# A change to a kernel

A Trainium2 kernel in Tile. Each change is traced through the code before it is run; then its result is given, and at the end why.

## The inputs

From the reference program:

~~~python
kernel_name = 'mk_prb_d1_jaxref_r8_73d949'
_drawn_inputs = setup_inputs
def setup_inputs(seed: int=0):
    np.random.seed(seed)
    _w = jnp.asarray
    def _L0_attn_setup():
        import jax, jax.numpy as jnp
        import numpy as np
        from math import sqrt
        ROPE_BASE = 6000.0
        def _rope_tables(seq_len, rope_dim, dtype):
            inv_freq = 1.0 / ROPE_BASE ** (jnp.arange(0, rope_dim, 2, dtype=jnp.float32) / rope_dim)
            t = jnp.arange(seq_len, dtype=jnp.float32)
            freqs = jnp.outer(t, inv_freq)
            emb = jnp.concatenate([freqs, freqs], axis=-1)
            return (jnp.cos(emb).astype(dtype), jnp.sin(emb).astype(dtype))
        def _rotate_half(x):
            x1, x2 = jnp.split(x, 2, axis=-1)
            return jnp.concatenate([-x2, x1], axis=-1)
        key = jax.random.key(seed)
        k1, k2, k3 = jax.random.split(key, 3)
        B, S, D = (2, 256, 128)
        H, DK = (16, 64)
        x = jax.random.normal(k1, (B, S, D), dtype=jnp.float32)
        W_qkv = jax.random.normal(k2, (3, H, DK, D), dtype=jnp.float32) * 0.02
        W_o = jax.random.normal(k3, (D, H * DK), dtype=jnp.float32) * 0.02
        return {'x': x, 'W_qkv': W_qkv, 'W_o': W_o}
    _L0_attn_in = _L0_attn_setup()
    def _L0_ffn_setup():
        import jax, jax.numpy as jnp
        import numpy as np
        TOP_K = 2
        key = jax.random.key(seed)
        ks = jax.random.split(key, 5)
        B, T, D, F, E = (2, 256, 128, 512, 8)
        x = jax.random.normal(ks[0], (B, T, D), dtype=jnp.float32)
        router_w = jax.random.normal(ks[1], (D, E + 1), dtype=jnp.float32) * 0.02
        router_b = jax.random.normal(ks[2], (E + 1,), dtype=jnp.float32) * 0.02
        w1 = jax.random.normal(ks[3], (E, D, F), dtype=jnp.float32) * 0.02
        w2 = jax.random.normal(ks[4], (E, F, D), dtype=jnp.float32) * 0.02
        return {'x': x, 'router_w': router_w, 'router_b': router_b, 'w1': w1, 'w2': w2}
    _L0_ffn_in = _L0_ffn_setup()
    _d = {'L0_attn_x': _L0_attn_in['x'], 'L0_attn_W_qkv': _L0_attn_in['W_qkv'], 'L0_attn_W_o': _L0_attn_in['W_o'], 'L0_ffn_router_w': _L0_ffn_in['router_w'], 'L0_ffn_router_b': _L0_ffn_in['router_b'], 'L0_ffn_w1': _L0_ffn_in['w1'], 'L0_ffn_w2': _L0_ffn_in['w2']}
    _x0 = _d['L0_attn_x']
    _d['L0_attn_x'] = jax.random.normal(jax.random.fold_in(jax.random.key(seed), 1), (32, 256, 128), dtype=_x0.dtype)
    del _x0
    return _d
def setup_inputs(seed=0):
    import zlib
    import numpy as np
    out = dict(_drawn_inputs(seed))
    spreads = {}
    factors = {'L0_ffn_router_b': 4.64,
     'L0_ffn_w1': 5.693,
     'L0_ffn_w2': 5.602,
     'L0_attn_W_qkv': 2.808,
     'L0_attn_W_o': 2.831}
    for name, (base, spread) in spreads.items():
        noise = np.random.default_rng([zlib.crc32(name.encode()), seed]).standard_normal(out[name].shape)
        drawn = base * np.exp(spread * noise) if base else spread * noise
        out[name] = jnp.asarray(drawn.astype(out[name].dtype))
    for name, factor in factors.items():
        out[name] = (out[name] * factor).astype(out[name].dtype)
    return out
~~~

## The kernel

This version passes the check below.

~~~python
import math
from contextlib import ExitStack
import numpy as np
import concourse.bass as bass
import concourse.tile as tile
from concourse import mybir
from concourse.masks import make_identity
from concourse._compat import with_exitstack
F32 = mybir.dt.float32
F32R = mybir.dt.float32r
BF16 = mybir.dt.bfloat16
I32 = mybir.dt.int32
U32 = mybir.dt.uint32
AF = mybir.ActivationFunctionType
ALU = mybir.AluOpType
AX = mybir.AxisListType
PSUM = bass.MemoryType.PSUM
DRAM = bass.MemoryType.DRAM
P = 128
SEQ = 256
D = 128
H = 16
DK = 64
FF = 512
E = 8
E1 = 9
GT = 512
BLK = 512
BIG = 1.0e30
ROPE_BASE = 6000.0
def n_blocks(ntok):
    return 2 * ntok // BLK + E
@with_exitstack
def tile_attention_moe(
    ctx: ExitStack,
    tc: tile.TileContext,
    x: bass.AP,
    wqk: bass.AP,
    wv: bass.AP,
    wo: bass.AP,
    rw: bass.AP,
    rb: bass.AP,
    w1: bass.AP,
    w2: bass.AP,
    rope: bass.AP,
    mask: bass.AP,
    tri: bass.AP,
    iota: bass.AP,
    out: bass.AP,
):
    nc = tc.nc
    NB_, S_, D_ = x.shape
    NTOK = NB_ * S_
    NT = NTOK // P
    NG = NTOK // GT
    NBLK = n_blocks(NTOK)
    NSLOT = NBLK * BLK
    NJ = NTOK // BLK
    xf = x.rearrange("b s d -> (b s) d")
    of = out.rearrange("b s d -> (b s) d")
    def grp(ap, g):
        return ap[g * GT : (g + 1) * GT, :].rearrange("(n p) d -> p n d", p=P)
    dram = ctx.enter_context(tc.tile_pool(name="dram", bufs=1, space=DRAM))
    dr3 = ctx.enter_context(tc.tile_pool(name="dr3", bufs=3, space=DRAM))
    cp = ctx.enter_context(tc.tile_pool(name="cp", bufs=1))
    p1 = ctx.enter_context(tc.tile_pool(name="p1", bufs=1))
    p2 = ctx.enter_context(tc.tile_pool(name="p2", bufs=2))
    p3 = ctx.enter_context(tc.tile_pool(name="p3", bufs=3))
    p4 = ctx.enter_context(tc.tile_pool(name="p4", bufs=4))
    psA = ctx.enter_context(tc.tile_pool(name="psA", bufs=2, space=PSUM))
    psS = ctx.enter_context(tc.tile_pool(name="psS", bufs=2, space=PSUM))
    psT = ctx.enter_context(tc.tile_pool(name="psT", bufs=2, space=PSUM))
    psO = ctx.enter_context(tc.tile_pool(name="psO", bufs=1, space=PSUM))
    psY = ctx.enter_context(tc.tile_pool(name="psY", bufs=1, space=PSUM))
    xnd = dram.tile([NTOK, D], F32, name="xnd")
    xnt = dram.tile([NG, P, 2, GT], F32, name="xnt")
    accd = dram.tile([NTOK, D], F32, name="accd")
    xg = dram.tile([NSLOT + NTOK, D], F32, name="xg")
    yg = dram.tile([NSLOT + P, D], F32, name="yg")
    wsc = dram.tile([E * P, 4 * FF], F32, name="wsc")
    ident = cp.tile([P, P], F32, name="ident")
    make_identity(nc, ident)
    rope_sb = cp.tile([P, 2, SEQ], F32, name="rope_sb")
    nc.sync.dma_start(rope_sb, rope)
    mask_sb = cp.tile([P, 384], F32, name="mask_sb")
    nc.sync.dma_start(mask_sb, mask)
    eps = cp.tile([P, 1], F32, name="eps")
    nc.vector.memset(eps, 1e-5)
    cosb = rope_sb[:, 0:1, :].to_broadcast([P, 2, SEQ])
    sinb = rope_sb[:, 1:2, :].to_broadcast([P, 2, SEQ])
    def split(hi, lo, src):
        nc.scalar.copy(hi, src)
        nc.vector.tensor_tensor(out=lo, in0=src, in1=hi.bitcast(F32), op=ALU.subtract)
    def mm3(ps, ah, al, bh, bl, first=True, last=True):
        nc.tensor.matmul(ps, ah, bh, start=first, stop=False)
        nc.tensor.matmul(ps, ah, bl, start=False, stop=False)
        nc.tensor.matmul(ps, al, bh, start=False, stop=last)
    NQK = 2 * 2 * 4 * P
    wqk_h = cp.tile([P, NQK], F32R, name="wqk_h")
    wqk_l = cp.tile([P, NQK], F32R, name="wqk_l")
    wv_h = cp.tile([P, H * DK], F32R, name="wv_h")
    wv_l = cp.tile([P, H * DK], F32R, name="wv_l")
    wo_h = cp.tile([P, 8, P], F32R, name="wo_h")
    wo_l = cp.tile([P, 8, P], F32R, name="wo_l")
    rw_h = cp.tile([P, 16], F32R, name="rw_h")
    rw_l = cp.tile([P, 16], F32R, name="rw_l")
    def load_split(hi, lo, src, n):
        for c in range(0, n, 512):
            m = min(512, n - c)
            t = p2.tile([P, 512], F32, tag="hg", name="wtmp")
            nc.sync.dma_start(t[:, :m], src[:, c : c + m])
            split(hi[:, c : c + m], lo[:, c : c + m], t[:, :m])
    rwt = cp.tile([P, 16], F32, name="rwt")
    nc.vector.memset(rwt, 0.0)
    nc.sync.dma_start(rwt[:, :E1], rw)
    split(rw_h, rw_l, rwt)
    load_split(wqk_h, wqk_l, wqk, NQK)
    load_split(wv_h, wv_l, wv, H * DK)
    load_split(wo_h.rearrange("p a b -> p (a b)"), wo_l.rearrange("p a b -> p (a b)"), wo, H * DK)
    rbb = cp.tile([P, E1], F32, name="rbb")
    nc.sync.dma_start(rbb, rb.partition_broadcast(P))
    tri_sb = cp.tile([P, P], BF16, name="tri_sb")
    ones_sb = cp.tile([P, P], BF16, name="ones_sb")
    trit = p2.tile([P, P], F32, tag="trit", name="trit", bufs=1)
    nc.sync.dma_start(trit, tri)
    nc.vector.tensor_copy(tri_sb, trit)
    nc.vector.memset(ones_sb, 1.0)
    NIO = iota.shape[1]
    iota_sb = cp.tile([P, NIO], F32, name="iota_sb")
    nc.sync.dma_start(iota_sb, iota)
    io_e = iota_sb[:, 0:E1]
    io_blk = iota_sb[:, 16 : 16 + NBLK]
    io_thr = iota_sb[:, 16 + NBLK : 16 + NBLK + NJ]
    io_p = iota_sb[:, NIO - 1 : NIO]
    io_tri = iota_sb[:, NIO - 65 : NIO - 1]
    mean = cp.tile([P, NT], F32, name="mean")
    rstd = cp.tile([P, NT], F32, name="rstd")
    def stats(g0, g1):
        n = (g1 - g0) * 4
        mv = p1.tile([P, NT, 2], F32, tag="mv", name="mv")
        for g in range(g0, g1):
            xt = p3.tile([P, 4, D], F32, tag="xt", name="xt")
            nc.sync.dma_start(xt, grp(xf, g))
            for i in range(4):
                bs = p4.tile([P, 6], F32, tag="bs", name="bs")
                nc.vector.bn_stats(out=bs, in_=xt[:, i, :])
                nc.vector.bn_aggr(out=mv[:, g * 4 + i, :], in_=bs)
        sl = slice(g0 * 4, g1 * 4)
        nc.vector.tensor_copy(mean[:, sl], mv[:, sl, 0])
        sd = p1.tile([P, NT], F32, tag="sd", name="sd")
        nc.scalar.activation(sd[:, sl], mv[:, sl, 1], AF.Sqrt, bias=eps)
        nc.vector.reciprocal(rstd[:, sl], sd[:, sl])
    lg = cp.tile([P, NT, E1], F32, name="lg")
    def norm(g):
        xt = p3.tile([P, 4, D], F32, tag="xt", name="xt")
        nc.sync.dma_start(xt, grp(xf, g))
        xn = p2.tile([P, 4, D], F32, tag="xn", name="xn")
        for i in range(4):
            t = g * 4 + i
            nc.vector.tensor_scalar(
                out=xn[:, i, :], in0=xt[:, i, :], scalar1=mean[:, t : t + 1], scalar2=rstd[:, t : t + 1],
                op0=ALU.subtract, op1=ALU.mult,
            )
        nc.sync.dma_start(grp(xnd, g), xn)
        ps = psA.tile([P, GT], F32, tag="psA", name="ps_xt")
        for i in range(4):
            nc.tensor.transpose(ps[:, i * P : (i + 1) * P], xn[:, i, :], ident)
        hl = p2.tile([P, 2, GT], F32R, tag="xhl", name="xhl")
        split(hl[:, 0, :], hl[:, 1, :], ps)
        nc.sync.dma_start(xnt[g], hl.bitcast(F32))
        pl = psA.tile([P, 4, 128], F32, tag="psA", name="ps_lg")
        for i in range(4):
            mm3(pl[:, i, 0:16], hl[:, 0, i * P : (i + 1) * P], hl[:, 1, i * P : (i + 1) * P], rw_h, rw_l)
        nc.vector.tensor_tensor(
            out=lg[:, g * 4 : g * 4 + 4, :], in0=pl[:, :, 0:E1],
            in1=rbb.unsqueeze(1).to_broadcast([P, 4, E1]), op=ALU.add,
        )
    def proj_steps(g, hq):
        st = {}
        def load():
            hl = p2.tile([P, 2, GT], F32R, tag="xhl2", name="xhl2")
            nc.sync.dma_start(hl.bitcast(F32), xnt[g])
            st["hl"] = hl
            st["dq"] = dr3.tile([8, DK, 2, GT], F32, tag="dq", name="dq")
            st["r1"] = p2.tile([P, 2, GT], F32, tag="r1", name="r1")
            st["r2"] = p2.tile([P, 2, GT], F32, tag="r2", name="r2")
            st["n"] = p1.tile([P, 2, 2, GT], F32, tag="nn", name="nn")
        def wcols(q, k):
            c = ((q * 2 + hq) * 4 + k) * P
            return wqk_h[:, c : c + P], wqk_l[:, c : c + P]
        def rot(q):
            hl = st["hl"]
            xs = []
            for k in range(2):
                wh, wl = wcols(q, k)
                ps = psA.tile([P, 2, SEQ], F32, tag="psA", name="ps_x")
                mm3(ps, wh, wl, hl[:, 0, :], hl[:, 1, :])
                a = p2.tile([P, 2, SEQ], F32, tag=f"ma{k}", name="ma", bufs=1)
                b = p2.tile([P, 2, SEQ], F32, tag=f"mb{k}", name="mb", bufs=1)
                nc.vector.tensor_tensor(out=a, in0=ps, in1=cosb, op=ALU.mult)
                nc.vector.tensor_tensor(out=b, in0=ps, in1=sinb, op=ALU.mult)
                xs.append((a, b))
            (x1c, x1s), (x2c, x2s) = xs
            v = lambda t: t[:, q, :].rearrange("p (a b) -> p a b", a=2)
            nc.gpsimd.tensor_tensor(out=v(st["r1"]), in0=x1c, in1=x2s, op=ALU.subtract)
            nc.gpsimd.tensor_tensor(out=v(st["r2"]), in0=x2c, in1=x1s, op=ALU.add)
        def keep(q):
            hl = st["hl"]
            for k in range(2):
                wh, wl = wcols(q, 2 + k)
                ps = psA.tile([P, GT], F32, tag="psA", name="ps_n")
                mm3(ps, wh, wl, hl[:, 0, :], hl[:, 1, :])
                nc.scalar.copy(st["n"][:, k, q, :], ps)
        def bounce():
            dq = st["dq"]
            f = lambda t: t.rearrange("p a b -> p (a b)")
            dv = dq.rearrange("h r a b -> h r (a b)")
            nc.sync.dma_start(dv[:, 0:16, :], f(st["r1"]))
            nc.sync.dma_start(dv[:, 16:32, :], f(st["r2"]))
            for k in range(2):
                nc.sync.dma_start(dv[4 * k : 4 * k + 4, 32:64, :], f(st["n"][:, k]))
            qk = p2.tile([P, 4, 2, GT], F32, tag="qk", name="qk")
            src = dq.rearrange("(j w) r a b -> (w r) j a b", w=2)
            for j in range(4):
                nc.sync.dma_start(qk[:, j], src[:, j])
            st["qk"] = qk
            st["v"] = p2.tile([P, 4, 8 * DK], F32, tag="v", name="v")
        def val(i):
            hl = st["hl"]
            ps = psA.tile([P, 8 * DK], F32, tag="psA", name="ps_v")
            c = slice(hq * 8 * DK, (hq + 1) * 8 * DK)
            t = slice(i * P, (i + 1) * P)
            mm3(ps, hl[:, 0, t], hl[:, 1, t], wv_h[:, c], wv_l[:, c])
            nc.scalar.copy(st["v"][:, i, :], ps)
        steps = [
            lambda: (load(), rot(0)), lambda: rot(1), lambda: keep(0), lambda: (keep(1), bounce()),
            lambda: val(0), lambda: val(1), lambda: val(2), lambda: val(3),
        ]
        return st, steps
    ysum = {}
    def attn_steps(g, hq, st):
        def pair(j, b):
            qk, v = st["qk"], st["v"]
            if b == 0:
                st["o"] = psO.tile([P, GT], F32, tag="psO", name="ps_o")
            po = st["o"]
            t0 = b * SEQ
            s = [psS.tile([P, 384], F32, tag="psS", name="ps_s") for _ in range(2)]
            for c in range(2):
                for w in range(2):
                    r = slice(w * DK, (w + 1) * DK)
                    o = s[w][:, 0:P] if c == 0 else s[w][:, P:384]
                    nc.tensor.matmul(
                        o, qk[r, j, 0, t0 + c * P : t0 + (c + 1) * P], qk[r, j, 1, t0 : t0 + (c + 1) * P],
                        start=True, stop=True,
                    )
            nm = p4.tile([P, 4], F32, tag="nm", name="nm")
            sm = p4.tile([P, 4], F32, tag="sm", name="sm")
            rs = p4.tile([P, 4], F32, tag="rs", name="rs")
            pr = []
            for w in range(2):
                e = p4.tile([P, 384], F32, tag="pr", name="pr")
                pr.append(e)
                for c in range(2):
                    q = slice(0, P) if c == 0 else slice(P, 384)
                    k = slice(2 * w + c, 2 * w + c + 1)
                    nc.vector.tensor_tensor_reduce(
                        out=s[w][:, q], in0=s[w][:, q], in1=mask_sb[:, q], scale=-0.125, scalar=3.0e38,
                        op0=ALU.add, op1=ALU.min, accum_out=nm[:, k],
                    )
                    nc.scalar.activation(e[:, q], s[w][:, q], AF.Exp, bias=nm[:, k], scale=-1.0, accum_out=sm[:, k])
            nc.vector.reciprocal(rs, sm)
            for w in range(2):
                e = pr[w]
                for c in range(2):
                    q = slice(0, P) if c == 0 else slice(P, 384)
                    nc.vector.tensor_scalar(
                        out=e[:, q], in0=e[:, q], scalar1=rs[:, 2 * w + c : 2 * w + c + 1], scalar2=None, op0=ALU.mult
                    )
                pt = psT.tile([P, 384], F32, tag="psT", name="ps_t")
                for c in range(3):
                    nc.tensor.transpose(pt[:, c * P : (c + 1) * P], e[:, c * P : (c + 1) * P], ident)
                et = p3.tile([P, 384], F32, tag="et", name="et")
                nc.scalar.copy(et, pt)
                oo = po[w * DK : (w + 1) * DK, t0 : t0 + SEQ]
                hc = (2 * j + w) * DK
                nc.tensor.matmul(oo, v[:, 2 * b, hc : hc + DK], et[:, 0:SEQ], start=True, stop=False)
                nc.tensor.matmul(oo[:, P:], v[:, 2 * b + 1, hc : hc + DK], et[:, SEQ:], start=False, stop=True)
        def mix(j):
            po = st["o"]
            oh = p2.tile([P, GT], F32R, tag="oh", name="oh")
            ol = p2.tile([P, GT], F32R, tag="ol", name="ol")
            split(oh, ol, po)
            c = hq * 4 + j
            if c == 0:
                ysum[g] = psY.tile([P, GT], F32, tag="psY", name="ps_y")
            mm3(ysum[g], wo_h[:, c, :], wo_l[:, c, :], oh, ol, first=c == 0, last=c == 7)
            if c == 7:
                finish(g)
        steps = []
        for j in range(4):
            steps.append(lambda j=j: pair(j, 0))
            steps.append(lambda j=j: (pair(j, 1), mix(j)))
        return steps
    def finish(g):
        ys = p2.tile([P, GT], F32, tag="ys", name="ys")
        nc.scalar.copy(ys, ysum[g])
        ps = psA.tile([P, 4, P], F32, tag="psA", name="ps_at")
        for i in range(4):
            nc.tensor.transpose(ps[:, i, :], ys[:, i * P : (i + 1) * P], ident)
        xt = p3.tile([P, 4, D], F32, tag="xt", name="xt")
        nc.sync.dma_start(xt, grp(xf, g))
        nc.vector.tensor_tensor(out=xt, in0=xt, in1=ps, op=ALU.add)
        nc.sync.dma_start(grp(accd, g), xt)
    gate = cp.tile([P, NT, 2], F32, name="gate")
    gid = cp.tile([P, NT], F32, name="gid")
    slot = cp.tile([P, 2, NT], I32, name="slot")
    gslot = cp.tile([P, 2, NT], I32, name="gslot")
    bidx = cp.tile([P, NBLK], I32, name="bidx")
    def zero_fill():
        z = p1.tile([P, D], F32, tag="zz", name="zz")
        nc.vector.memset(z, 0.0)
        n = NSLOT // P
        for i in range(0, n, 8):
            nc.gpsimd.dma_start(xg[i * P : (i + 8) * P, :].rearrange("(n p) d -> p n d", p=P), z.unsqueeze(1).to_broadcast([P, 8, D]))
        nc.gpsimd.dma_start(yg[NSLOT:, :], z)
    def expert_weights():
        for e in range(E):
            t = p2.tile([P, 2, FF], F32, tag="wt", name="ewt")
            nc.sync.dma_start(t[:, 0, :], w1[e])
            nc.sync.dma_start(t[:, 1, :], w2[e])
            hl = p2.tile([P, 2, 2, FF], F32R, tag="wt", name="ehl")
            split(hl[:, 0], hl[:, 1], t)
            nc.sync.dma_start(wsc[e * P : (e + 1) * P, :], hl.bitcast(F32).rearrange("p a b c -> p (a b c)"))
    def route():
        B3 = [P, NT, E1]
        n3 = NT * E1
        big = [p2.tile([P, 4 * FF], F32, tag="wt", name="r_big") for _ in range(2)]
        view = lambda k, i: big[k][:, i * n3 : (i + 1) * n3].rearrange("p (a b) -> p a b", b=E1)
        mx = p1.tile([P, NT], F32, tag="r_a", name="r_a")
        nc.vector.tensor_reduce(out=mx, in_=lg, axis=AX.X, op=ALU.max)
        pb = view(0, 0)
        nc.vector.tensor_tensor(out=pb, in0=lg, in1=mx.unsqueeze(2).to_broadcast(B3), op=ALU.subtract)
        nc.scalar.activation(pb, pb, AF.Exp)
        sm = p1.tile([P, NT], F32, tag="r_a", name="r_s")
        nc.vector.tensor_reduce(out=sm, in_=pb, axis=AX.X, op=ALU.add)
        nc.vector.reciprocal(sm, sm)
        nc.vector.tensor_tensor(out=pb, in0=pb, in1=sm.unsqueeze(2).to_broadcast(B3), op=ALU.mult)
        tv = p2.tile([P, NT, 8], F32, tag="xb", name="r_tv")
        ti = p2.tile([P, NT, 8], U32, tag="hg", name="r_ti")
        for t in range(NT):
            nc.vector.max(out=tv[:, t, :], in_=pb[:, t, :])
            nc.vector.max_index(out=ti[:, t, :], in_max=tv[:, t, :], in_values=pb[:, t, :])
        nc.vector.tensor_copy(gate, tv[:, :, 0:2])
        ix = p1.tile([P, 2, NT], F32, tag="r_ix", name="r_ix")
        for c in range(2):
            nc.vector.tensor_copy(ix[:, c, :], ti[:, :, c])
        oh = [view(0, 1), view(0, 2)]
        for c in range(2):
            nc.vector.tensor_tensor(
                out=oh[c], in0=ix[:, c, :].unsqueeze(2).to_broadcast(B3),
                in1=io_e.unsqueeze(1).to_broadcast(B3), op=ALU.is_equal,
            )
        t0 = p1.tile([P, NT], F32, tag="r_a", name="r_t0")
        nc.vector.tensor_tensor(out=gid, in0=oh[0][:, :, E], in1=gate[:, :, 0], op=ALU.mult)
        nc.vector.tensor_tensor(out=t0, in0=oh[1][:, :, E], in1=gate[:, :, 1], op=ALU.mult)
        nc.vector.tensor_tensor(out=gid, in0=gid, in1=t0, op=ALU.add)
        m = p1.tile(B3, BF16, tag="r_m", name="r_m")
        nc.vector.tensor_tensor(out=m, in0=oh[0], in1=oh[1], op=ALU.add)
        pre = view(1, 0)
        tot = pb
        HT = min(32, NT)
        for dst, lhs in ((pre, tri_sb), (tot, ones_sb)):
            for a in range(0, NT, HT):
                ps = psA.tile([P, HT, E1], F32, tag="psA", name="ps_r")
                nc.tensor.matmul(ps, lhs, m[:, a : a + HT, :], start=True, stop=True)
                nc.vector.tensor_copy(dst[:, a : a + HT, :], ps)
        cum = [view(1, 1), view(1, 2)]
        cur, k, i = tot, 1, 0
        while k < NT:
            nxt = cum[i]
            nc.vector.tensor_copy(nxt[:, 0:k, :], cur[:, 0:k, :])
            nc.vector.tensor_tensor(out=nxt[:, k:, :], in0=cur[:, k:, :], in1=cur[:, : NT - k, :], op=ALU.add)
            cur, k, i = nxt, 2 * k, 1 - i
        nc.vector.tensor_tensor(out=pre, in0=pre, in1=cur, op=ALU.add)
        nc.vector.tensor_tensor(out=pre, in0=pre, in1=tot, op=ALU.subtract)
        cnt = cur[:, NT - 1, 0:E]
        cmp_ = p1.tile([P, E, NJ], F32, tag="r_cmp", name="r_cmp")
        nc.vector.tensor_tensor(
            out=cmp_, in0=cnt.unsqueeze(2).to_broadcast([P, E, NJ]),
            in1=io_thr.unsqueeze(1).to_broadcast([P, E, NJ]), op=ALU.is_gt,
        )
        nb = p1.tile([P, E], F32, tag="r_nb", name="r_nb")
        nc.vector.tensor_reduce(out=nb, in_=cmp_, axis=AX.X, op=ALU.add)
        c2 = p1.tile([P, E, E], F32, tag="r_c2", name="r_c2")
        nc.vector.tensor_tensor(
            out=c2, in0=nb.unsqueeze(1).to_broadcast([P, E, E]),
            in1=io_tri.rearrange("p (a b) -> p a b", a=E), op=ALU.mult,
        )
        beg = p1.tile([P, E], F32, tag="r_beg", name="r_beg")
        end = p1.tile([P, E], F32, tag="r_end", name="r_end")
        nc.vector.tensor_reduce(out=beg, in_=c2, axis=AX.X, op=ALU.add)
        nc.vector.tensor_tensor(out=end, in0=beg, in1=nb, op=ALU.add)
        base = p1.tile([P, E1], F32, tag="r_base", name="r_base")
        nc.vector.memset(base, float(NSLOT))
        nc.vector.tensor_scalar(out=base[:, 0:E], in0=beg, scalar1=float(BLK), scalar2=None, op0=ALU.mult)
        nc.vector.tensor_tensor(out=pre, in0=pre, in1=base.unsqueeze(1).to_broadcast(B3), op=ALU.add)
        for c in range(2):
            nc.vector.tensor_tensor(out=oh[c], in0=oh[c], in1=pre, op=ALU.mult)
            nc.vector.tensor_reduce(out=t0, in_=oh[c], axis=AX.X, op=ALU.add)
            nc.vector.tensor_copy(slot[:, c, :], t0)
            nc.vector.tensor_scalar(out=t0, in0=t0, scalar1=float(NSLOT), scalar2=None, op0=ALU.min)
            nc.vector.tensor_copy(gslot[:, c, :], t0)
        be = big[0][:, 3 * n3 : 3 * n3 + NBLK * E].rearrange("p (a b) -> p a b", b=E)
        nc.vector.tensor_tensor(
            out=be, in0=io_blk.unsqueeze(2).to_broadcast([P, NBLK, E]),
            in1=end.unsqueeze(1).to_broadcast([P, NBLK, E]), op=ALU.is_ge,
        )
        ej = p1.tile([P, NBLK], F32, tag="r_ej", name="r_ej")
        nc.vector.tensor_reduce(out=ej, in_=be, axis=AX.X, op=ALU.add)
        nc.vector.tensor_scalar(out=ej, in0=ej, scalar1=float(E - 1), scalar2=float(P), op0=ALU.min, op1=ALU.mult)
        nc.vector.tensor_scalar(out=ej, in0=ej, scalar1=io_p, scalar2=None, op0=ALU.add)
        nc.vector.tensor_copy(bidx, ej)
    def scatter(g):
        xn = p2.tile([P, 4, D], F32, tag="xn", name="xn")
        nc.sync.dma_start(xn, grp(xnd, g))
        for i in range(4):
            for c in range(2):
                t = g * 4 + i
                nc.gpsimd.indirect_dma_start(
                    out=xg[:, :], out_offset=bass.IndirectOffsetOnAxis(ap=slot[:, c, t : t + 1], axis=0),
                    in_=xn[:, i, :], in_offset=None,
                )
    def block(j):
        wt = p2.tile([P, 2, 2, FF], F32R, tag="wt", name="wt")
        nc.gpsimd.indirect_dma_start(
            out=wt.bitcast(F32).rearrange("p a b c -> p (a b c)"), out_offset=None, in_=wsc[:, :],
            in_offset=bass.IndirectOffsetOnAxis(ap=bidx[:, j : j + 1], axis=0),
        )
        xb = p2.tile([P, 4, D], F32, tag="xb", name="xb")
        rows = slice(j * BLK, (j + 1) * BLK)
        nc.sync.dma_start(xb, xg[rows, :].rearrange("(n p) d -> p n d", p=P))
        ps = psT.tile([P, BLK], F32, tag="psT", name="ps_xb")
        for i in range(4):
            nc.tensor.transpose(ps[:, i * P : (i + 1) * P], xb[:, i, :], ident)
        hl = p2.tile([P, 2, BLK], F32R, tag="xhl", name="xbl")
        split(hl[:, 0], hl[:, 1], ps)
        py = psY.tile([P, BLK], F32, tag="psY", name="ps_my")
        for f in range(4):
            fc = slice(f * P, (f + 1) * P)
            ph = psA.tile([P, BLK], F32, tag="psA", name="ps_h")
            mm3(ph, wt[:, 0, 0, fc], wt[:, 1, 0, fc], hl[:, 0, :], hl[:, 1, :])
            hg = p2.tile([P, BLK], F32, tag="hg", name="hg")
            nc.scalar.activation(hg, ph, AF.Gelu)
            hh = p2.tile([P, 2, BLK], F32R, tag="hh", name="hh")
            nc.vector.tensor_copy(hh[:, 0], hg)
            nc.vector.tensor_tensor(out=hh[:, 1], in0=hg, in1=hh[:, 0].bitcast(F32), op=ALU.subtract)
            mm3(py, wt[:, 0, 1, fc], wt[:, 1, 1, fc], hh[:, 0], hh[:, 1], first=f == 0, last=f == 3)
        ys = p2.tile([P, BLK], F32, tag="ys", name="mys")
        nc.scalar.copy(ys, py)
        pt = psT.tile([P, 4, P], F32, tag="psT", name="ps_yt")
        for i in range(4):
            nc.tensor.transpose(pt[:, i, :], ys[:, i * P : (i + 1) * P], ident)
        yt = p2.tile([P, 4, D], F32, tag="oh", name="yt")
        nc.scalar.copy(yt, pt)
        nc.sync.dma_start(yg[rows, :].rearrange("(n p) d -> p n d", p=P), yt)
    def combine(g):
        xn = p2.tile([P, 4, D], F32, tag="xn", name="xn")
        nc.sync.dma_start(xn, grp(xnd, g))
        ac = p3.tile([P, 4, D], F32, tag="xt", name="xt")
        nc.sync.dma_start(ac, grp(accd, g))
        yy = [p2.tile([P, 4, D], F32, tag=("xb", "hg")[c], name="yy") for c in range(2)]
        for i in range(4):
            t = g * 4 + i
            for c in range(2):
                nc.gpsimd.indirect_dma_start(
                    out=yy[c][:, i, :], out_offset=None, in_=yg[:, :],
                    in_offset=bass.IndirectOffsetOnAxis(ap=gslot[:, c, t : t + 1], axis=0),
                )
        for i in range(4):
            t = g * 4 + i
            for src, gt in ((xn, gid[:, t : t + 1]), (yy[0], gate[:, t, 0:1]), (yy[1], gate[:, t, 1:2])):
                nc.vector.scalar_tensor_tensor(
                    out=ac[:, i, :], in0=src[:, i, :], scalar=gt, in1=ac[:, i, :], op0=ALU.mult, op1=ALU.add
                )
        nc.sync.dma_start(grp(of, g), ac)
    stats(0, 1)
    norm(0)
    if NG > 1:
        stats(1, NG)
    units = [(g, hq) for g in range(NG) for hq in range(2)]
    zero_fill()
    st, steps = proj_steps(*units[0])
    for s in steps:
        s()
    expert_weights()
    extra = [lambda g=g: norm(g) for g in range(1, NG)]
    per = max(1, -(-len(extra) // max(1, (NG - 1))))
    extra += [route] + [lambda g=g: scatter(g) for g in range(NG)]
    mid = NG
    for u, (g, hq) in enumerate(units):
        if u == mid:
            while extra:
                extra.pop(0)()
            for j in range(NBLK):
                block(j)
            extra = [lambda g=g: combine(g) for g in range(NG)]
            done = 0
        for _ in range(2):
            if extra and (u < mid or done < g):
                extra.pop(0)()
                if u >= mid:
                    done += 1
        a = attn_steps(g, hq, st)
        nst, nsteps = ({}, [])
        if u + 1 < len(units):
            nst, nsteps = proj_steps(*units[u + 1])
        for i in range(8):
            a[i]()
            if i < len(nsteps):
                nsteps[i]()
        st = nst
    for f in extra:
        f()
_INS = ["x", "wqk", "wv", "wo", "rw", "rb", "w1", "w2", "rope", "mask", "tri", "iota"]
def constants(ntok):
    inv = (1.0 / np.float32(ROPE_BASE) ** (np.arange(0, 32, 2, dtype=np.float32) / np.float32(32))).astype(np.float32)
    ang = np.outer(np.arange(SEQ, dtype=np.float32), inv).astype(np.float32)
    rope = np.stack([np.cos(ang), np.sin(ang)]).astype(np.float32)
    rope = np.ascontiguousarray(np.tile(rope.transpose(2, 0, 1), (8, 1, 1)))
    dm = np.triu(np.full((P, P), -BIG, np.float32), 1)
    mask = np.concatenate([dm, np.zeros((P, P), np.float32), dm], axis=1)
    tri = np.triu(np.ones((P, P), np.float32), 1)
    nblk, nj = n_blocks(ntok), ntok // BLK
    row = np.zeros(16 + nblk + nj + 65, np.float32)
    row[:E1] = np.arange(E1)
    row[16 : 16 + nblk] = np.arange(nblk)
    row[16 + nblk : 16 + nblk + nj] = np.arange(nj) * BLK
    row[16 + nblk + nj : -1] = np.tril(np.ones((E, E), np.float32), -1).ravel()
    iota = np.tile(row, (P, 1)).astype(np.float32)
    iota[:, -1] = np.arange(P)
    return {"rope": rope, "mask": mask, "tri": tri, "iota": iota}
def layout(L0_attn_x, L0_attn_W_qkv, L0_attn_W_o, L0_ffn_router_w, L0_ffn_router_b, L0_ffn_w1, L0_ffn_w2):
    w = np.asarray(L0_attn_W_qkv)
    qk = w[:2].reshape(2, 2, 8, DK, D)
    parts = [qk[:, :, :, 0:16], qk[:, :, :, 16:32], qk[:, :, 0:4, 32:64], qk[:, :, 4:8, 32:64]]
    qk = np.stack([p.reshape(2, 2, P, D) for p in parts], axis=2)
    wqk = qk.reshape(2 * 2 * 4 * P, D).T
    wv = w[2].reshape(H * DK, D).T
    wo = np.asarray(L0_attn_W_o).T.reshape(8, P, D).transpose(1, 0, 2).reshape(P, 8 * D)
    w2 = np.asarray(L0_ffn_w2).reshape(E, 4, P, D).transpose(0, 2, 1, 3).reshape(E, P, 4 * D)
    d = {
        "x": L0_attn_x, "wqk": wqk, "wv": wv, "wo": wo, "rw": L0_ffn_router_w, "rb": L0_ffn_router_b,
        "w1": L0_ffn_w1, "w2": w2,
    }
    d = {k: np.ascontiguousarray(v) for k, v in d.items()}
    d.update(constants(L0_attn_x.shape[0] * L0_attn_x.shape[1]))
    return d
def kernel(**inputs):
    import concourse.bacc as bacc
    from concourse.bass_utils import run_bass_kernel_spmd
    data = layout(**inputs)
    nc = bacc.Bacc("TRN2", target_bir_lowering=False, num_devices=1)
    arrays, args = {}, []
    for name in _INS:
        a = data[name]
        arrays[f"in_{name}"] = a
        args.append(nc.dram_tensor(f"in_{name}", a.shape, mybir.dt.from_np(a.dtype), kind="ExternalInput").ap())
    shape = data["x"].shape
    args.append(nc.dram_tensor("out_0", shape, F32, kind="ExternalOutput").ap())
    with tile.TileContext(nc) as tc:
        tile_attention_moe(tc, *args)
    r = run_bass_kernel_spmd(nc, [arrays], core_ids=[0])
    return r.results[0]["out_0"]
~~~

## The check

Each version is built for the chip and then run in the instruction-level simulator with its race detector on. The run must end, and the outputs must be finite and agree with the reference within bounds. A version can fail by a data race, a semaphore race, a deadlock, NaN or inf, wrong values, a read of memory that it has not written, or a refusal by the build. The simulator fills memory that was never written with NaN and refuses most reads of bytes that still belong to an earlier tile. Tile gives a tile its slot at its first write; tiles of one tag take their slots in the order in which the code first writes them, while other ready work may be reordered; a deadlock over slots is found when the kernel is built. The race detector takes semaphore waits and drains, with what follows from them, as order. Queue order serves between TensorE's matmuls and transposes, except in the row-tile case below; on another engine it does not order a compute instruction's write after an earlier compute instruction's read, whatever the distance. It also counts as data races, when nothing orders them, two engines on one PSUM bank and 32-partition quadrant, reads included; two matmuls from different row tiles of one tiling mode into one bank and quadrant; and two Pool instructions in which different Q7 cores both read or both write the same 16 partitions, the cores being counted from each operand's start partition. A wait on an engine's compute instruction covers its earlier compute instructions. Most reads of SBUF or PSUM bytes last written under another tensor's name are refused, padding included.

## Change 1, to the kernel above

~~~diff
--- before.py
+++ after.py
@@ -67,6 +67,7 @@
     p2 = ctx.enter_context(tc.tile_pool(name="p2", bufs=2))
     p3 = ctx.enter_context(tc.tile_pool(name="p3", bufs=3))
     p4 = ctx.enter_context(tc.tile_pool(name="p4", bufs=4))
+    p6 = ctx.enter_context(tc.tile_pool(name="p6", bufs=6))
     psA = ctx.enter_context(tc.tile_pool(name="psA", bufs=2, space=PSUM))
     psS = ctx.enter_context(tc.tile_pool(name="psS", bufs=2, space=PSUM))
     psT = ctx.enter_context(tc.tile_pool(name="psT", bufs=2, space=PSUM))
@@ -219,10 +220,10 @@
             nc.sync.dma_start(dv[:, 16:32, :], f(st["r2"]))
             for k in range(2):
                 nc.sync.dma_start(dv[4 * k : 4 * k + 4, 32:64, :], f(st["n"][:, k]))
-            qk = p2.tile([P, 4, 2, GT], F32, tag="qk", name="qk")
+            qk = [p6.tile([P, 2, GT], F32, tag="qk", name="qk") for _ in range(4)]
             src = dq.rearrange("(j w) r a b -> (w r) j a b", w=2)
             for j in range(4):
-                nc.sync.dma_start(qk[:, j], src[:, j])
+                nc.sync.dma_start(qk[j], src[:, j])
             st["qk"] = qk
             st["v"] = p2.tile([P, 4, 8 * DK], F32, tag="v", name="v")
         def val(i):
@@ -238,70 +239,71 @@
         ]
         return st, steps
     ysum = {}
-    def attn_steps(g, hq, st):
-        def pair(j, b):
-            qk, v = st["qk"], st["v"]
-            if b == 0:
-                st["o"] = psO.tile([P, GT], F32, tag="psO", name="ps_o")
-            po = st["o"]
-            t0 = b * SEQ
-            s = [psS.tile([P, 384], F32, tag="psS", name="ps_s") for _ in range(2)]
+    class Step:
+        pass
+    def scores(p):
+        qk, t0 = p.st["qk"][p.j], p.b * SEQ
+        s = [psS.tile([P, 384], F32, tag="psS", name="ps_s") for _ in range(2)]
+        for c in range(2):
+            for w in range(2):
+                r = slice(w * DK, (w + 1) * DK)
+                o = s[w][:, 0:P] if c == 0 else s[w][:, P:384]
+                nc.tensor.matmul(
+                    o, qk[r, 0, t0 + c * P : t0 + (c + 1) * P], qk[r, 1, t0 : t0 + (c + 1) * P],
+                    start=True, stop=True,
+                )
+        nm = p4.tile([P, 4], F32, tag="nm", name="nm")
+        p.sm = p4.tile([P, 4], F32, tag="sm", name="sm")
+        p.pr = []
+        for w in range(2):
+            e = p6.tile([P, 384], F32, tag="pr", name="pr")
+            p.pr.append(e)
             for c in range(2):
-                for w in range(2):
-                    r = slice(w * DK, (w + 1) * DK)
-                    o = s[w][:, 0:P] if c == 0 else s[w][:, P:384]
-                    nc.tensor.matmul(
-                        o, qk[r, j, 0, t0 + c * P : t0 + (c + 1) * P], qk[r, j, 1, t0 : t0 + (c + 1) * P],
-                        start=True, stop=True,
-                    )
-            nm = p4.tile([P, 4], F32, tag="nm", name="nm")
-            sm = p4.tile([P, 4], F32, tag="sm", name="sm")
-            rs = p4.tile([P, 4], F32, tag="rs", name="rs")
-            pr = []
-            for w in range(2):
-                e = p4.tile([P, 384], F32, tag="pr", name="pr")
-                pr.append(e)
-                for c in range(2):
-                    q = slice(0, P) if c == 0 else slice(P, 384)
-                    k = slice(2 * w + c, 2 * w + c + 1)
-                    nc.vector.tensor_tensor_reduce(
-                        out=s[w][:, q], in0=s[w][:, q], in1=mask_sb[:, q], scale=-0.125, scalar=3.0e38,
-                        op0=ALU.add, op1=ALU.min, accum_out=nm[:, k],
-                    )
-                    nc.scalar.activation(e[:, q], s[w][:, q], AF.Exp, bias=nm[:, k], scale=-1.0, accum_out=sm[:, k])
-            nc.vector.reciprocal(rs, sm)
-            for w in range(2):
-                e = pr[w]
-                for c in range(2):
-                    q = slice(0, P) if c == 0 else slice(P, 384)
-                    nc.vector.tensor_scalar(
-                        out=e[:, q], in0=e[:, q], scalar1=rs[:, 2 * w + c : 2 * w + c + 1], scalar2=None, op0=ALU.mult
-                    )
-                pt = psT.tile([P, 384], F32, tag="psT", name="ps_t")
-                for c in range(3):
-                    nc.tensor.transpose(pt[:, c * P : (c + 1) * P], e[:, c * P : (c + 1) * P], ident)
-                et = p3.tile([P, 384], F32, tag="et", name="et")
-                nc.scalar.copy(et, pt)
-                oo = po[w * DK : (w + 1) * DK, t0 : t0 + SEQ]
-                hc = (2 * j + w) * DK
-                nc.tensor.matmul(oo, v[:, 2 * b, hc : hc + DK], et[:, 0:SEQ], start=True, stop=False)
-                nc.tensor.matmul(oo[:, P:], v[:, 2 * b + 1, hc : hc + DK], et[:, SEQ:], start=False, stop=True)
-        def mix(j):
-            po = st["o"]
+                q = slice(0, P) if c == 0 else slice(P, 384)
+                k = slice(2 * w + c, 2 * w + c + 1)
+                nc.vector.tensor_tensor_reduce(
+                    out=s[w][:, q], in0=s[w][:, q], in1=mask_sb[:, q], scale=-0.125, scalar=3.0e38,
+                    op0=ALU.add, op1=ALU.min, accum_out=nm[:, k],
+                )
+                nc.scalar.activation(e[:, q], s[w][:, q], AF.Exp, bias=nm[:, k], scale=-1.0, accum_out=p.sm[:, k])
+    def flip(p):
+        rs = p4.tile([P, 4], F32, tag="rs", name="rs")
+        nc.vector.reciprocal(rs, p.sm)
+        p.et = []
+        for w in range(2):
+            e = p.pr[w]
+            for c in range(2):
+                q = slice(0, P) if c == 0 else slice(P, 384)
+                nc.vector.tensor_scalar(
+                    out=e[:, q], in0=e[:, q], scalar1=rs[:, 2 * w + c : 2 * w + c + 1], scalar2=None, op0=ALU.mult
+                )
+            pt = psT.tile([P, 384], F32, tag="psT", name="ps_t")
+            for c in range(3):
+                nc.tensor.transpose(pt[:, c * P : (c + 1) * P], e[:, c * P : (c + 1) * P], ident)
+            et = p4.tile([P, 384], F32, tag="et", name="et")
+            nc.scalar.copy(et, pt)
+            p.et.append(et)
+    def mix_in(p):
+        st, j, b, t0 = p.st, p.j, p.b, p.b * SEQ
+        if b == 0:
+            st["o"] = psO.tile([P, GT], F32, tag="psO", name="ps_o")
+        po, v = st["o"], st["v"]
+        for w in range(2):
+            et = p.et[w]
+            oo = po[w * DK : (w + 1) * DK, t0 : t0 + SEQ]
+            hc = (2 * j + w) * DK
+            nc.tensor.matmul(oo, v[:, 2 * b, hc : hc + DK], et[:, 0:SEQ], start=True, stop=False)
+            nc.tensor.matmul(oo[:, P:], v[:, 2 * b + 1, hc : hc + DK], et[:, SEQ:], start=False, stop=True)
+        if b == 1:
             oh = p2.tile([P, GT], F32R, tag="oh", name="oh")
             ol = p2.tile([P, GT], F32R, tag="ol", name="ol")
             split(oh, ol, po)
-            c = hq * 4 + j
+            c = p.hq * 4 + j
             if c == 0:
-                ysum[g] = psY.tile([P, GT], F32, tag="psY", name="ps_y")
-            mm3(ysum[g], wo_h[:, c, :], wo_l[:, c, :], oh, ol, first=c == 0, last=c == 7)
+                ysum[p.g] = psY.tile([P, GT], F32, tag="psY", name="ps_y")
+            mm3(ysum[p.g], wo_h[:, c, :], wo_l[:, c, :], oh, ol, first=c == 0, last=c == 7)
             if c == 7:
-                finish(g)
-        steps = []
-        for j in range(4):
-            steps.append(lambda j=j: pair(j, 0))
-            steps.append(lambda j=j: (pair(j, 1), mix(j)))
-        return steps
+                finish(p.g)
     def finish(g):
         ys = p2.tile([P, GT], F32, tag="ys", name="ys")
         nc.scalar.copy(ys, ysum[g])
@@ -498,28 +500,42 @@
     per = max(1, -(-len(extra) // max(1, (NG - 1))))
     extra += [route] + [lambda g=g: scatter(g) for g in range(NG)]
     mid = NG
+    todo = []
+    sts = {0: st}
+    flow = []
     for u, (g, hq) in enumerate(units):
-        if u == mid:
+        for j in range(4):
+            for b in range(2):
+                p = Step()
+                p.u, p.g, p.hq, p.j, p.b = u, g, hq, j, b
+                flow.append(p)
+    def tick(i):
+        if i < len(flow):
+            p = flow[i]
+            p.st = sts[p.u]
+            scores(p)
+        if 0 <= i - 1 < len(flow):
+            flip(flow[i - 1])
+        if 0 <= i - 2 < len(flow):
+            mix_in(flow[i - 2])
+    done = 0
+    for i in range(len(flow) + 2):
+        u, k = divmod(i, 8)
+        if k == 2 and u == mid:
             while extra:
                 extra.pop(0)()
             for j in range(NBLK):
                 block(j)
             extra = [lambda g=g: combine(g) for g in range(NG)]
-            done = 0
-        for _ in range(2):
-            if extra and (u < mid or done < g):
-                extra.pop(0)()
-                if u >= mid:
-                    done += 1
-        a = attn_steps(g, hq, st)
-        nst, nsteps = ({}, [])
-        if u + 1 < len(units):
-            nst, nsteps = proj_steps(*units[u + 1])
-        for i in range(8):
-            a[i]()
-            if i < len(nsteps):
-                nsteps[i]()
-        st = nst
+        if k == 0 and u + 1 < len(units):
+            sts[u + 1], todo = proj_steps(*units[u + 1])
+        if k % 4 == 0 and extra and (u < mid or done < u // 2 - 1):
+            extra.pop(0)()
+            if u >= mid:
+                done += 1
+        tick(i)
+        if todo:
+            todo.pop(0)()
     for f in extra:
         f()
 _INS = ["x", "wqk", "wv", "wo", "rw", "rb", "w1", "w2", "rope", "mask", "tri", "iota"]
~~~

### Trace

1. The hunks in order.
 - New SBUF pool `p6`, six slots per tag.
 - `bounce`: one `[P,4,2,GT]` tile becomes four `[P,2,GT]` tiles of tag `qk` in `p6`.
 - `attn_steps` is replaced by `scores` (psS, nm, sm, pr), `flip` (rs, psT, et) and `mix_in` (psO, oh, ol, psY, `finish`). `pr` moves from four slots to six and `et` from three to four.
 - The driver becomes `flow` plus `tick(i)`, which runs scores(i), flip(i-1), mix_in(i-2). Extras pop at `k % 4 == 0`, and the expert blocks come at `k == 2 and u == mid`.

2. Sizes. NTOK = 32*256 = 8192, so NT = 64, NG = 16, NBLK = 40 and `units` has 32 entries. `flow` has 256 entries and the loop runs i = 0..257. Per partition, qk was 2*16 = 32 KiB and is 6*4 = 24 KiB. pr goes from 4*1.5 to 6*1.5, which adds 3 KiB, and et adds 1.5 KiB. The net is 3.5 KiB less. PSUM stays at 2+2+2+1+1 = 8 banks.

3. Shapes of the split qk. `src[:, j]` is [128, 2, 512] and `qk[j]` is a tile of [P, 2, GT]. The scores read `qk[r, 0, ...]` with `qk = p.st["qk"][p.j]`, the same numbers as the old `qk[r, j, 0, ...]`. Both operands start on partition 0 or 64 together, so they remain legal.

4. Are six qk slots enough? Unit u+1 writes its four tiles in `bounce`, the fourth step popped, at i = 8u+3 after `tick(8u+3)`. Scores have then covered j=0 (ticks 8u, 8u+1) and j=1 (8u+2, 8u+3). Live are j=2 and j=3 of unit u, and four new ones make six exactly. In rotation, new tile 2 takes the slot of unit u's j=0 and new tile 3 that of j=1, both with their last readers already in the code. There is no forward wait.

5. Do the steps arrive before their readers? `todo` is set at k = 0 and popped once per i, so all eight steps finish at k = 7. `sts[u+1]` exists from i = 8u, and its "qk" and "v" before tick 8(u+1). Unit 0 has run all its steps before the loop, and `sts = {0: st}` holds it. At u = 31 nothing new is made and `todo` is empty.

6. v has two slots. The tile of u+1 is first written by `val(0)` at k = 4 of unit u. The slot it needs belonged to unit u-1, whose last mix_in is flow 8u-1 at tick 8u+1. That read is earlier in the code, so the suspicion raised by the two-tick lag ends there.

7. Pipeline tags at tick i.
 - pr: scores(i) writes two while the two of i-1 are live, so four of six.
 - sm: two of four live. nm is written and read inside scores, and rs inside flip.
 - et: flip(i-1) writes two while the two of i-2 still wait for mix_in(i-2), so four of four. The next flip comes after mix_in(i-2), whose matmuls are the last readers. Three slots would have blocked; four do not.

8. psS: scores(i+1) needs both banks of step i. Their last readers are the Exp activations, now inside scores itself. The two row tiles (rows 0-63 and 64-127) write `s[0]` and `s[1]`, two live tiles in separate banks. A bank changing row tile must first be released by ScalarE, which waited on the VectorE result of the earlier matmul, so a semaphore chain orders the two writes.

9. psO has one bank. It is allocated in mix_in at b = 0, finished and split at b = 1 one tick later, before the next b = 0. Inside it, `start=True` for b = 1 clears the has_written bits of the bank and its quadrants, not data. The b = 0 group is complete by then, so its values survive, and w = 0 and w = 1 cover different quadrants. The sums are those of the old code.

10. psY has one bank, shared by `ysum` and `block`. finish(g) comes from flow 16g+15, at tick 16g+17. The next `ysum` is created by flow 16g+17, at tick 16g+19. For g = 7 these are ticks 129 and 131. The blocks are issued at i = 16*8+2 = 130, before `tick(130)`, whose mix_in(128) has b = 0 and only takes psO. Would k = 0 have held ysum[7] across the blocks? Yes, but k = 2 lies in the gap, so no cycle forms.

11. What is in flight over the blocks: xhl2, r1, r2, nn, dq, pr, sm, et, qk, v. `block` uses wt, xb, xhl, hg, hh, ys, oh, psA, psT, psY. No tag is shared with anything still live; oh's mix_in reader at tick 129 is already in the code, and every `pt` of flip is copied within flip.

12. Extras before mid: 15 norms, route and 16 scatters make 32. Pops fall at i = 0, 4, ..., 124, which is 32. At i = 128 `extra` is empty, so the condition `done < u // 2 - 1` (0 < 7) pops nothing. Norms against loads: unit 2 loads `xnt[1]` at i = 8, and norm(1) was popped at i = 0. Unit 4 loads `xnt[2]` at i = 24, after norm(2) at i = 4. Later ones have more margin. route is at i = 60, after norm(15) at i = 56; its big tiles begin and end within one call and it takes only psA among PSUM tags, which nothing holds between steps.

13. Combines. combine(g) needs accd of g, written at tick 16g+17. The guard allows it only when g < u//2 - 1, so u >= 2g+4 and i >= 16g+32. The first, combine(0), comes at i = 132, after blocks at 130. At u = 31, done has reached 14. At i = 256, u = 32 allows combine(14), with finish(14) at 241. combine(15) runs after the loop, and finish(15) was at tick 257.

14. Tail and names. Tick 256 runs flip(255) and mix_in(254); tick 257 runs mix_in(255). `p.st` is set in tick before scores, `p.pr` and `p.sm` in scores, `p.et` in flip, each before its reader. No call to `attn_steps` remains. `done` is used only in the outer function body, so no nested assignment trouble arises.

15. Engines. No new instruction kind appears: the Pool operations in `rot` keep matching partitions, and VectorE writes into PSUM stay fp32. All added distance is between tile accesses whose waits Tile generates. The race detector therefore meets the same dependency kinds as before.

16. Weighing. The tightest new accesses are et (four of four), qk (six of six) and psY around the blocks. They are closed by `mix_in(flow[i - 2])` preceding the next flip, by `tick(i)` preceding the `bounce` pop, and by `k == 2 and u == mid`. No value or order of accumulation changes. The forecast is a pass, with a small remainder for scheduling effects not visible in the code.

Verdict before the run: it passes the check (chance of passing: 91 in 100).

### Result

The version passed the check.

## Why change 1 passed

A near version deadlocked:

~~~text
DeadlockException: Deadlock detected!
Tile wt_9049 (needed by I-9052, InstDMACopy from kernel.py::438) is waiting for a slot of tag 'wt' (without tag= or offset=, a tile's tag is its name) of pool 'p2' (bufs=2); all of that tag's slots are held by wt_8903, wt_8976.
Tile xt_12370 (needed by I-12371, InstDMACopy from kernel.py::473) is waiting for a slot of tag 'xt' (without tag= or offset=, a tile's tag is its name) of pool 'p3' (bufs=3); all of that tag's slots are held by xt_11825, xt_11985, xt_12131.
[cut]
~~~

From that version to this one:

~~~diff
--- before.py
+++ after.py
@@ -522,13 +522,12 @@
     for i in range(len(flow) + 2):
         u, k = divmod(i, 8)
-        if k == 0 and u < len(units):
-            if u == mid:
-                while extra:
-                    extra.pop(0)()
-                for j in range(NBLK):
-                    block(j)
-                extra = [lambda g=g: combine(g) for g in range(NG)]
-            if u + 1 < len(units):
-                sts[u + 1], todo = proj_steps(*units[u + 1])
+        if k == 2 and u == mid:
+            while extra:
+                extra.pop(0)()
+            for j in range(NBLK):
+                block(j)
+            extra = [lambda g=g: combine(g) for g in range(NG)]
+        if k == 0 and u + 1 < len(units):
+            sts[u + 1], todo = proj_steps(*units[u + 1])
         if k % 4 == 0 and extra and (u < mid or done < u // 2 - 1):
             extra.pop(0)()
~~~

The riskiest place is `psY`, which has one bank shared by `ysum` and `block`'s `py`. `mix_in` runs two ticks behind `scores`, so `ysum[7]` is written from tick 115 and last read by `finish(7)` at tick 129. `ysum[8]` starts at tick 131. `if k == 2 and u == mid` puts the 40 blocks at i = 130, before that tick, when no access to `ysum[7]` is still to come in the code.

The near version issued them at `k == 0`, i = 128, before `mix_in(126)` and `mix_in(127)`. `py` then needs the bank of `ysum[7]`, whose release needs `flip(127)`, issued at tick 128. Its `ps_t` tiles come after the blocks' `ps_yt` in tag `psT`, and `ps_yt` needs `py`. The rule, from the check text, is that tiles of one tag are first written in code order.

The message fits. `wt_9049` waits on `wt_8903` and `wt_8976`, likely two earlier blocks stalled on `py`. The `xt` wait is likely a later consequence. The printed part does not name `psY`, but the differing lines move only the blocks and the extras around them. In the kernel before the change, `mix` and `finish` of a unit were issued within that unit, so the bank was free at `u == mid`.

On a chip. No chip run of this version is shown, and a pass in the simulator leaves that open.

The trace in hindsight. The forecast was right. Step 10 decided it: ticks 129 and 131 recount correctly, and it foresaw that k = 0 would hold `ysum[7]` across the blocks. It left out how `psT`'s order closes the cycle. Step 7's "Three slots would have blocked" is unproved and not run: the matmuls of `mix_in(i-2)`, which free the old `et`, may be scheduled ahead of the waiting copy, and the printed code shows no tag order that holds them behind it. The counts of 258 loop trips, 32 extras and 14 combines by u = 31 hold. The result settles the doubts over `et`, `qk`, `pr` and the tail for the build and simulator only. No step rested on left-out lines.

To carry over. When a software pipeline delays the last use of a single-slot PSUM tile, recount the tick of its final read and next first write, and check that other code taking that slot is issued between them; follow tags shared with the delayed work for a cycle.
